# Attention probability staging: eight rotating fp16 high/low buffers between the scalar and vector engines and the transposing DMAs

A Trainium2 kernel in raw Bass, reviewed for correctness before it was run.

## The reference

~~~python
import numpy as np
import jax
import jax.numpy as jnp
def _softmax(x, axis=-1):
    return jax.nn.softmax(x, axis=axis)
def _gelu(x):
    return jax.nn.gelu(x, approximate=True)
def _silu(x):
    return jax.nn.silu(x)
def _sigmoid(x):
    return jax.nn.sigmoid(x)
def _layernorm(x, axis=-1, eps=1e-05):
    m = jnp.mean(x, axis=axis, keepdims=True)
    v = jnp.var(x, axis=axis, keepdims=True)
    return (x - m) / jnp.sqrt(v + eps)
def _scatter_add(tgt, idx, src, axis=0):
    return tgt.at[idx].add(src)
def _segment_sum(src, seg, n):
    return jax.ops.segment_sum(src, seg, n)
kernel_name = 'mk_seq_preln_d1_jaxref_r8_e99c20'
def setup_inputs(seed: int=0):
    np.random.seed(seed)
    _w = jnp.asarray
    def _L0_attn_setup():
        import jax, jax.numpy as jnp
        import numpy as np
        B, S, H = (1, 256, 512)
        NH = 32
        Q_LORA, KV_LORA = (192, 64)
        QK_NOPE, QK_ROPE = (128, 64)
        Q_HEAD = QK_NOPE + QK_ROPE
        V_HEAD = 128
        key = jax.random.key(seed)
        ks = jax.random.split(key, 12)
        def lin(k, out_d, in_d):
            s = 1.0 / np.sqrt(in_d)
            return jax.random.uniform(k, (out_d, in_d), jnp.float32, -s, s)
        return {'hidden_size': jax.random.normal(ks[0], (B, S, H), jnp.float32), 'Wq_c': lin(ks[1], Q_LORA, H), 'bq_c': jnp.zeros((Q_LORA,), jnp.float32), 'Wq_up': lin(ks[2], NH * Q_HEAD, Q_LORA), 'bq_up': jnp.zeros((NH * Q_HEAD,), jnp.float32), 'Wkv_c': lin(ks[3], KV_LORA + QK_ROPE, H), 'bkv_c': jnp.zeros((KV_LORA + QK_ROPE,), jnp.float32), 'Wkv_up': lin(ks[4], NH * (QK_NOPE + V_HEAD), KV_LORA), 'bkv_up': jnp.zeros((NH * (QK_NOPE + V_HEAD),), jnp.float32), 'Wo': lin(ks[5], H, V_HEAD), 'bo': jnp.zeros((H,), jnp.float32)}
    _L0_attn_in = _L0_attn_setup()
    def _L0_ffn_setup():
        import jax, jax.numpy as jnp
        import numpy as np
        import math
        D = 512
        TOKENS = (4, 256)
        P = 0.8
        def conn_dense(kernel, x):
            w = jnp.where(kernel, jnp.asarray(1.0, x.dtype), jnp.asarray(-1.0, x.dtype))
            return x @ w
        def ei_dense(x, kernel, scale, p):
            in_dim = x.shape[-1]
            ne = round(in_dim * p)
            x_exc = x[..., :ne]
            x_inh = x[..., ne:]
            xx = jnp.concatenate([x_exc, -p / (1.0 - p) * x_inh], axis=-1)
            return scale * conn_dense(kernel, xx)
        key = jax.random.key(seed)
        ks = jax.random.split(key, 4)
        x = jax.random.normal(ks[0], (*TOKENS, D), dtype=jnp.float32)
        k0 = jax.random.bernoulli(ks[1], 0.5, (D, D))
        k1 = jax.random.bernoulli(ks[2], 0.5, (D, D))
        k2 = jax.random.bernoulli(ks[3], 0.5, (D, D))
        s = jnp.asarray(1.0 / math.sqrt(D), dtype=jnp.float32)
        return {'x': x, 'k0': k0, 's0': s, 'k1': k1, 's1': s, 'k2': k2, 's2': s}
    _L0_ffn_in = _L0_ffn_setup()
    _d = {'L0_attn_hidden_size': _L0_attn_in['hidden_size'], 'L0_attn_Wq_c': _L0_attn_in['Wq_c'], 'L0_attn_bq_c': _L0_attn_in['bq_c'], 'L0_attn_Wq_up': _L0_attn_in['Wq_up'], 'L0_attn_bq_up': _L0_attn_in['bq_up'], 'L0_attn_Wkv_c': _L0_attn_in['Wkv_c'], 'L0_attn_bkv_c': _L0_attn_in['bkv_c'], 'L0_attn_Wkv_up': _L0_attn_in['Wkv_up'], 'L0_attn_bkv_up': _L0_attn_in['bkv_up'], 'L0_attn_Wo': _L0_attn_in['Wo'], 'L0_attn_bo': _L0_attn_in['bo'], 'L0_ffn_k0': _L0_ffn_in['k0'], 'L0_ffn_s0': _L0_ffn_in['s0'], 'L0_ffn_k1': _L0_ffn_in['k1'], 'L0_ffn_s1': _L0_ffn_in['s1'], 'L0_ffn_k2': _L0_ffn_in['k2'], 'L0_ffn_s2': _L0_ffn_in['s2']}
    _x0 = _d['L0_attn_hidden_size']
    _d['L0_attn_hidden_size'] = jax.random.normal(jax.random.fold_in(jax.random.key(seed), 1), (2, 1024, 512), dtype=_x0.dtype)
    del _x0
    return _d
def reference(L0_attn_hidden_size, L0_attn_Wq_c, L0_attn_bq_c, L0_attn_Wq_up, L0_attn_bq_up, L0_attn_Wkv_c, L0_attn_bkv_c, L0_attn_Wkv_up, L0_attn_bkv_up, L0_attn_Wo, L0_attn_bo, L0_ffn_k0, L0_ffn_s0, L0_ffn_k1, L0_ffn_s1, L0_ffn_k2, L0_ffn_s2):
    def _L0_attn_ref(hidden_size, Wq_c, bq_c, Wq_up, bq_up, Wkv_c, bkv_c, Wkv_up, bkv_up, Wo, bo):
        import jax, jax.numpy as jnp
        import numpy as np
        B, S, H = (1, 256, 512)
        NH = 32
        Q_LORA, KV_LORA = (192, 64)
        QK_NOPE, QK_ROPE = (128, 64)
        Q_HEAD = QK_NOPE + QK_ROPE
        V_HEAD = 128
        b, s, _ = hidden_size.shape
        q_c = hidden_size @ Wq_c.T + bq_c
        q = (q_c @ Wq_up.T + bq_up).reshape(b, s, NH, Q_HEAD).transpose(0, 2, 1, 3)
        kv = hidden_size @ Wkv_c.T + bkv_c
        kv_nope, kv_rope = (kv[..., :KV_LORA], kv[..., KV_LORA:])
        kvu = (kv_nope @ Wkv_up.T + bkv_up).reshape(b, s, NH, QK_NOPE + V_HEAD).transpose(0, 2, 1, 3)
        k_nope, v = (kvu[..., :QK_NOPE], kvu[..., QK_NOPE:])
        k_rope = jnp.broadcast_to(kv_rope[:, None, :, :], (b, NH, s, QK_ROPE))
        k = jnp.concatenate([k_nope, k_rope], axis=-1)
        scores = jnp.einsum('bhqd,bhkd->bhqk', q, k) / np.sqrt(Q_HEAD)
        attn = jax.nn.softmax(scores, axis=-1)
        o = jnp.einsum('bhqk,bhkv->bhqv', attn, v)
        out = jnp.einsum('bhsv,Hv->bsH', o, Wo) + bo
        return out
    def _L0_ffn_ref(x, k0, s0, k1, s1, k2, s2):
        import jax, jax.numpy as jnp
        import numpy as np
        import math
        D = 512
        TOKENS = (4, 256)
        P = 0.8
        def conn_dense(kernel, x):
            w = jnp.where(kernel, jnp.asarray(1.0, x.dtype), jnp.asarray(-1.0, x.dtype))
            return x @ w
        def ei_dense(x, kernel, scale, p):
            in_dim = x.shape[-1]
            ne = round(in_dim * p)
            x_exc = x[..., :ne]
            x_inh = x[..., ne:]
            xx = jnp.concatenate([x_exc, -p / (1.0 - p) * x_inh], axis=-1)
            return scale * conn_dense(kernel, xx)
        h = s0 * conn_dense(k0, x)
        h = jax.nn.relu(h) * 2.0
        h = ei_dense(h, k1, s1, P)
        h = jax.nn.relu(h) * 2.0
        return ei_dense(h, k2, s2, P)
    x = L0_attn_hidden_size
    x = x + _L0_attn_ref(_layernorm(x, axis=-1), L0_attn_Wq_c, L0_attn_bq_c, L0_attn_Wq_up, L0_attn_bq_up, L0_attn_Wkv_c, L0_attn_bkv_c, L0_attn_Wkv_up, L0_attn_bkv_up, L0_attn_Wo, L0_attn_bo)
    x = x + _L0_ffn_ref(_layernorm(x, axis=-1), L0_ffn_k0, L0_ffn_s0, L0_ffn_k1, L0_ffn_s1, L0_ffn_k2, L0_ffn_s2)
    return x
_drawn_inputs = setup_inputs
def setup_inputs(seed=0):
    import zlib
    import numpy as np
    out = dict(_drawn_inputs(seed))
    spreads = {'L0_attn_bq_c': (0.0, 0.8),
     'L0_attn_bq_up': (0.0, 0.8),
     'L0_attn_bkv_c': (0.0, 0.1),
     'L0_attn_bkv_up': (0.0, 0.1),
     'L0_attn_bo': (0.0, 0.1)}
    factors = {'L0_attn_Wq_c': 3.935, 'L0_attn_Wq_up': 3.698}
    for name, (base, spread) in spreads.items():
        noise = np.random.default_rng([zlib.crc32(name.encode()), seed]).standard_normal(out[name].shape)
        drawn = base * np.exp(spread * noise) if base else spread * noise
        out[name] = jnp.asarray(drawn.astype(out[name].dtype))
    for name, factor in factors.items():
        out[name] = (out[name] * factor).astype(out[name].dtype)
    return out
~~~

## The kernel before

This version passed the check below.

Parts that the change does not touch are left out, as marked.

~~~python
from contextlib import ExitStack
from functools import partial
import numpy as np
import concourse.bass as bass
from concourse import mybir
F32 = mybir.dt.float32
F32R = mybir.dt.float32r
F16 = mybir.dt.float16
U8 = mybir.dt.uint8
I32 = mybir.dt.int32
ACT = mybir.ActivationFunctionType
ALU = mybir.AluOpType
AX = mybir.AxisListType
ds = bass.ds
P = 128
NH = 32
NOPE, ROPE, VH = 128, 64, 128
QHEAD = NOPE + ROPE
QL, KVL = 192, 64
QB = QL - P
HID = 512
KT = HID // P
BATCH, SEQ = 2, 1024
TOK = BATCH * SEQ
TT = TOK // P
BLK = 512
NB = TOK // BLK
UN = BLK // P
KEYT = SEQ // P
NG = NB * NH
EPS = 1e-5
SCALE = float(1.0 / np.sqrt(QHEAD))
EXC = round(HID * 0.8)
INH = float(np.float32(-0.8 / (1.0 - 0.8)))
R_WK = QL
R_BK = R_WK + KVL
R_BQ = R_BK + 1
R_QR = R_BQ + 1
R_N = R_QR + 2 * ROPE
HG = 4
LIFT = float(12 * np.log(2.0))
NORM_MAX = 23.0
TINY = 1e-30
def f32(ap):
    return ap.bitcast(F32)
def prepare(nc, dram, keep):
    with ExitStack() as ctx:
        sb = lambda n, s, d=F32: ctx.enter_context(nc.sbuf_tensor(n, s, d))
        ps = lambda n: ctx.enter_context(nc.psum_tensor(n, [P, 512], F32))
        sem = lambda n: ctx.enter_context(nc.semaphore(n))
# ... lines 51 to 94 left out
        W = 66
        B0 = UN * KVL
        REACH, TERM, TOP = 3, 6, 7
# ... lines 98 to 107 left out
        def _(pool):
# ... lines 109 to 121 left out
            for j in range(3):
                c = slice(j * P, (j + 1) * P)
                nc.gpsimd.tensor_tensor(wlL[:, :, c], wl[:, :, c], f32(wlH[:, :, c]), ALU.subtract).then_inc(wlL_ready, 1)
            def scale_rope(n, i):
                pool.wait_ge(raw_in[i], 16 * n + 16)
# ... lines 127 to 129 left out
            def low_latents(n, which):
                tok = ds(n * BLK, BLK)
                for j in which:
# ... lines 133 to 135 left out
                    nc.gpsimd.tensor_tensor(keep[part + "L"][0:rows, tok], src[0:rows, :], high if j == 0 else f32(high),
                                            ALU.subtract).then_inc(latent_low, 1)
            nc.gpsimd.memset(wsum[:], 0.0).then_inc(wsum_clear, 1)
            nc.gpsimd.memset(f32(split[1][:, :, 0, :]), 0.0).then_inc(wsum_clear, 1)
# ... lines 140 to 185 left out
        def _(pe):
            mm = nc.tensor.matmul
            def turned(n, tiles):
                for t in tiles:
                    pe.wait_ge(xnL_ready, UN * n + t + 1)
# ... lines 191 to 214 left out
            def head(n):
                pe.wait_ge(const, 6)
                turned(n, range(UN))
                pe.wait_ge(wabs_ready, 1)
                for k in range(KT):
# ... lines 220 to 225 left out
            def turn(n, nxt):
# ... lines 227 to 238 left out
                else:
                    project(n, range(3))
                    turned(nxt, (0, 1))
                    absorb(n, 0)
                pe.wait_ge(n_out, n + 1)
                pe.wait_ge(proj_out, 3 * n + 2)
                if nxt is not None:
                    turned(nxt, (2, 3))
                turn_back(n)
                if nxt is not None:
# ... lines 249 to 278 left out
        def _(act):
# ... lines 280 to 282 left out
            def read_turned(n, tiles):
                for t in tiles:
                    act.wait_ge(xn_used, UN * n + t + 2)
                    nc.scalar.activation(xnH[:, :, t * P:(t + 1) * P], psT[t % 2][:].rearrange("p (k c) -> p k c", k=KT),
                                         ACT.Copy).then_inc(xnH_ready, 1)
            def read_absorbed(n, i):
                g = 2 * n + i
                act.wait_ge(absorbed, g + 1)
                act.wait_ge(split_done, g + 1)
                heads = ds(g * HG, HG)
                nc.scalar.activation(full[:, :, 0, 0:KVL], vA[:, :, 0:KVL], ACT.Copy, scale=SCALE)
                nc.scalar.activation(full[0:QB, :, 1, 0:KVL], vB[0:QB, :, 0:KVL], ACT.Copy, scale=SCALE)
                nc.scalar.activation(wcA[:, heads], vA[:, :, KVL], ACT.Copy, scale=SCALE)
                nc.scalar.activation(wcB[0:QB, heads], vB[0:QB, :, KVL], ACT.Copy, scale=SCALE)
                nc.scalar.activation(keep["beff"][0:KVL, heads], vB[QB:P, :, KVL + 1], ACT.Copy,
                                     scale=SCALE).then_inc(emptied, 1)
            def head(n):
# ... lines 300 to 302 left out
                act.wait_ge(w_in, 32)
                nc.scalar.activation(wlH[:], wl[:], ACT.Copy).then_inc(wlH_ready, 1)
                nc.scalar.activation(wabs[:, :, 0:P], wl[:, :, 0:P], ACT.Abs).then_inc(wabs_ready, 1)
                nc.scalar.activation(pbabs[:], pb[:], ACT.Abs).then_inc(wabs_ready, 1)
# ... lines 307 to 349 left out
            act.wait_ge(bsum_done, 1)
            nc.scalar.activation(bsum[0:NH, :], psA[0:NH, 0:1], ACT.Copy).then_inc(bsum_out, 1)
            act.wait_ge(bsum_out, 1)
            act.wait_ge(q_step, 2)
# ... lines 354 to 359 left out
        def _(dve):
            v = nc.vector
            def norm(n):
# ... lines 363 to 377 left out
                for t in range(UN):
                    v.tensor_scalar(xn[:, t, :], rows(t), mv[:, t, 0:1], rstd[:, t:t + 1],
                                    ALU.subtract, ALU.mult).then_inc(xn_ready, 1)
            def low_turned(n, tiles):
                for t in tiles:
                    dve.wait_ge(xnH_ready, UN * n + t + 1)
                    at = (slice(None), slice(None), slice(t * P, (t + 1) * P))
                    v.tensor_tensor(xnL[at], psT[t % 2][:].rearrange("p (k c) -> p k c", k=KT), f32(xnH[at]),
                                    ALU.subtract).then_inc(xnL_ready, 1)
            def split_absorbed(n, i):
                g = 2 * n + i
# ... lines 389 to 399 left out
                dve.wait_ge(half_done, 2 * g + 1)
                v.tensor_tensor(low, full[:, :, 0, :], f32(high), ALU.subtract)
                dve.wait_ge(half_done, 2 * g + 2)
                v.tensor_tensor(split[i][QB:P, :, 2, :], full[0:QB, :, 1, :], f32(split[i][0:QB, :, 2, :]),
                                ALU.subtract).then_inc(split_done, 1)
            def scales_of_latents():
                dve.wait_ge(bound_done, 1)
# ... lines 407 to 447 left out
                dve.wait_ge(q_step, 8)
                v.tensor_scalar(qpower[:].bitcast(I32), qpower[:].bitcast(I32), 0x7F800000, None,
                                ALU.bitwise_and).then_inc(q_step, 1)
                dve.wait_ge(q_step, 9)
                v.tensor_scalar(keep["unscale"][:], qpower[:], 2.0 ** -14, None, ALU.mult).then_inc(q_step, 1)
                dve.wait_ge(q_step, 10)
                v.reciprocal(qpower[:], keep["unscale"][:]).then_inc(q_step, 1)
                dve.wait_ge(q_step, 11)
                v.tensor_tensor(keep["qscale"][:], qpower[:], kinv[:], ALU.mult).then_inc(q_step, 1)
                dve.wait_ge(q_step, 12)
                v.tensor_scalar(keep["beff"][:], keep["beff"][:], keep["qscale"][:, 0:1], None, ALU.mult)
            def head(n):
                norm(n)
                low_turned(n, range(UN))
                scales_of_latents()
            def turn(n, nxt):
                if nxt is not None:
                    norm(nxt)
                if nxt is not None:
                    low_turned(nxt, (0, 1))
                split_absorbed(n, 0)
                if nxt is not None:
                    low_turned(nxt, (2, 3))
                split_absorbed(n, 1)
                if nxt is None:
                    dve.wait_ge(qbound_done, 1)
                    v.tensor_copy(rooted[:, 0:2], psT[0][:, 0:2]).then_inc(q_step, 1)
                    dve.wait_ge(emptied, groups + 1)
                    v.tensor_copy(wcAH[:], wcA[:]).then_inc(wc_high, 1)
                    v.tensor_copy(wcBHL[0:QB, :], wcB[0:QB, :]).then_inc(wc_high, 1)
                    dve.wait_ge(wc_high, 2)
                    v.tensor_tensor(wcAL[:], wcA[:], f32(wcAH[:]), ALU.subtract)
                    v.tensor_tensor(wcBHL[QB:P, :], wcB[0:QB, :], f32(wcBHL[0:QB, :]), ALU.subtract).then_inc(wc_ready, 1)
                dve.wait_ge(n_done, n + 1)
                four = psN[:, 0:UN * KVL].rearrange("p (u c) -> p u c", u=UN)
                kvn = keep["kvn"][:, ds(UN * n, UN), :]
                v.tensor_copy(kvn[:, :, 0:KVL], four).then_inc(n_high, 1)
                dve.wait_ge(n_high, n + 1)
                v.tensor_tensor(kvn[:, :, KVL:P], four, kvn[:, :, 0:KVL], ALU.subtract).then_inc(n_out, 1)
            turns(dve, head, turn)
            reach_of_queries()
            scale_of_queries()
            dve.wait_ge(c_done, 1)
            v.tensor_copy(keep["c_all"][:].rearrange("p (n h u) -> p n u h", n=NB, h=NH),
                          psA[:].rearrange("p (n u h) -> p n u h", n=NB, h=NH)).then_inc(c_ready, 1)
            dve.wait_ge(c_ready, 1)
            v.scalar_tensor_tensor(out=keep["c_lift"][:], in0=keep["c_all"][:], scalar=LIFT, in1=keep["c_all"][:],
                                   op0=ALU.add, op1=ALU.subtract)
SLOTS = 3
def attention(nc, dram, keep):
    with ExitStack() as ctx:
        sb = lambda n, s, d=F32: ctx.enter_context(nc.sbuf_tensor(n, s, d))
        sem = lambda n: ctx.enter_context(nc.semaphore(n))
        weff, weff_in = keep["weff"], keep["weff_in"]
        wv = [sb(f"wv{i}", [P, VH]) for i in range(2)]
        wvH, wvL = keep["wvH"], keep["wvL"]
        qef = [sb(f"qef{i}", [P, BLK]) for i in range(2)]
        qeH = [sb(f"qeH{i}", [P, BLK], F16) for i in range(3)]
        qeL = [sb(f"qeL{i}", [P, BLK], F16) for i in range(3)]
        halves = [sb(f"halves{i}", [P, 2, SEQ], F16) for i in range(UN)]
        PT = [sb(f"PT{i}", [P, 2 * KEYT, BLK], F16) for i in range(2)]
        wvs = sb("wv_scaled", [KVL, VH])
        onorm, onormH, onormL = (keep[n] for n in ("onorm", "onormH", "onormL"))
        row = [sb(f"recip_row{i}", [P, BLK]) for i in range(2)]
        mx, shift, rs, recip = (sb(n, [P, 2 * UN]) for n in ("mx", "shift", "rs", "recip"))
        row1, one2, sized = sb("row1", [P, KT, 2]), sb("one2", [P, 2]), sb("sized", [P, 2])
        bv, ones = sb("bv", [NH, VH]), sb("ones_row", [NH, BLK])
        unit = sb("unit_tile", [P, VH])
        S = ctx.enter_context(nc.psum_tensor("S", [P, SLOTS, SEQ], F32))
        O = ctx.enter_context(nc.psum_tensor("O", [P, BLK], F32))
        V = ctx.enter_context(nc.psum_tensor("V", [P, BLK], F32))
        wv_in = [sem(f"wv_in{i}") for i in range(2)]
        turned = [sem(f"turned{i}") for i in range(UN)]
        weff_next = [sem(f"weff_next{i}") for i in range(2)]
        names = ("bv_in", "ones_set", "scores_ready", "max_ready", "shift_ready", "probs_ready",
                 "high_out", "low_out", "recip_ready", "row_filled", "pv_done", "onorm_ready", "wv_done", "vsum_out",
                 "wv_split", "onorm_high", "onorm_low", "ffn_in", "row_ready", "bo_added", "projected0", "summed0",
                 "stats0", "std0_done", "rstd0_done", "sign_ready", "q_filled", "q_high", "q_copied", "q_low", "row_out")
        (bv_in, ones_set, scores_ready, max_ready, shift_ready, probs_ready, high_out, low_out,
         recip_ready, row_filled, pv_done, onorm_ready, wv_done, vsum_out,
         wv_split, onorm_high, onorm_low, ffn_in, row_ready, bo_added, projected0, summed0,
         stats0, std0_done, rstd0_done, sign_ready, q_filled, q_high, q_copied, q_low, row_out) = (sem(n) for n in names)
        ident = keep["ident"]
        projection = [V[:]] * (UN - 1) + [S[:, 0, 0:BLK]]
        block = ctx.enter_context(nc.Block())
        def steps(eng, body, after=2):
            for g in range(NG):
                body(g, g // NH, g % NH, g % 2)
            for g in range(NG, NG + after):
                body(g, NB, g - NG, g % 2)
        def exists(g):
            return 0 <= g < NG
        def turns(g, par):
            return g // 2 + 1
        @block.sync
        def _(sp):
            sp.dma_start(bv[:], dram["bv"]).then_inc(bv_in, 16)
            sp.dma_start(keep["x0"][:], dram["x"][0:BLK, :].rearrange("(t p) d -> p t d", p=P)).then_inc(ffn_in, 16)
            sp.dma_start(keep["wo"][:], dram["woT"]).then_inc(ffn_in, 16)
            sp.dma_start(keep["bo"][:], dram["bo"].partition_broadcast(P)).then_inc(ffn_in, 16)
            for j in range(3):
                sp.dma_start(keep["flags"][:, j], dram[f"k{j}"].rearrange("(k p) n -> p k n", p=P)).then_inc(ffn_in, 16)
                sp.dma_start(keep["sc"][:, j:j + 1], dram[f"s{j}"].partition_broadcast(P)).then_inc(ffn_in, 16)
            def turn(g, u, par):
                sp.wait_ge(low_out, UN * g + u + 1)
                sp.dma_start(PT[par][:, :, u * P:(u + 1) * P], halves[u][:].rearrange("p t s -> p (t s)"),
                             transpose=True).then_inc(turned[u], 16)
            def body(g, b, h, par):
                if exists(g):
                    if g >= 2:
                        sp.wait_ge(pv_done, g - 1)
                    for u in range(UN):
                        turn(g, u, par)
            steps(sp, body, after=0)
        @block.gpsimd
        def _(pool):
            copied = sem("wv_copied")
            nc.gpsimd.memset(ones[:], 1.0).then_inc(ones_set, 1)
            nc.gpsimd.memset(unit[:], 1.0).then_inc(ones_set, 1)
            pool.wait_ge(ones_set, 2)
            nc.gpsimd.tensor_scalar(unit[:], unit[:], keep["inv"][:], None, ALU.mult).then_inc(ones_set, 1)
            pool.wait_ge(ones_set, 3)
            row, row2 = keep["row"], keep["row2"]
            def rows():
                nc.gpsimd.memset(keep["eps4"][:], EPS)
                nc.gpsimd.memset(row[:], 1.0).then_inc(row_ready, 1)
                pool.wait_ge(row_ready, 1)
                nc.gpsimd.affine_select(out=row[:], in_=row[:], compare_op=ALU.is_ge, fill=INH, base=EXC - 1,
                                        pattern=[[-P, KT]], channel_multiplier=-1).then_inc(row_ready, 1)
                pool.wait_ge(row_ready, 2)
                nc.gpsimd.tensor_scalar(row2[:, :, 0], row[:], 2.0, None, ALU.mult).then_inc(row_ready, 1)
                nc.gpsimd.tensor_scalar(row2[:, :, 1], row[:], -1.0, None, ALU.mult).then_inc(row_ready, 1)
            def signed_rows():
                pool.wait_ge(sign_ready, 2)
                pool.wait_ge(row_ready, 4)
                nc.gpsimd.tensor_scalar(row1[:], row2[:], keep["sign"][:, 1:2], None, ALU.mult).then_inc(row_ready, 1)
                pool.wait_ge(row_ready, 5)
                nc.gpsimd.tensor_scalar(row1[:], row1[:], 2.0 ** -8, None, ALU.mult).then_inc(row_ready, 1)
                nc.gpsimd.tensor_scalar(one2[:, 0:1], keep["sign"][:, 0:1], 2.0, None, ALU.mult).then_inc(row_ready, 1)
                nc.gpsimd.tensor_scalar(one2[:, 1:2], keep["sign"][:, 0:1], -1.0, None, ALU.mult).then_inc(row_ready, 1)
            def weights(j, k):
                pool.wait_ge(row_ready, 8)
                twice, minus = ((one2[:, 0:1], one2[:, 1:2]), (row1[:, k, 0:1], row1[:, k, 1:2]),
                                (row2[:, k, 0:1], row2[:, k, 1:2]))[j]
                nc.gpsimd.tensor_scalar(keep[f"w{j}"][:, k, :], keep["flags"][:, j, k, :], twice, minus, ALU.mult, ALU.add)
            def biased(t):
                nc.gpsimd.tensor_tensor(keep["x0"][:, t, :], keep["x0"][:, t, :], keep["bo"][:], ALU.add).then_inc(bo_added, 1)
            ahead = {20 + t: partial(biased, t) for t in range(UN)} | {28: rows, 36: signed_rows}
            ahead |= {40 + 2 * (KT * j + k): partial(weights, j, k) for j in range(3) for k in range(KT)}
            def split_q(k):
                pool.wait_ge(q_copied, k + 1)
                nc.gpsimd.tensor_copy(qeH[k % 3][:], qef[k % 2][:]).then_inc(q_high, 1)
                pool.wait_ge(q_high, k + 1)
                nc.gpsimd.tensor_tensor(qeL[k % 3][:], qef[k % 2][:], qeH[k % 3][:], ALU.subtract).then_inc(q_low, 1)
            def load_weights(k):
                pool.wait_ge(q_filled, k - 1)
# ... lines 604 to 607 left out
            split_q(1)
            def body(g, b, h, par):
                if exists(g - 2) and exists(g - 1):
                    pool.wait_ge(onorm_ready, g - 1)
# ... lines 612 to 614 left out
                    pool.wait_ge(onorm_high, g - 1)
                    nc.gpsimd.tensor_tensor(onormL[:], onorm[0:KVL, :], f32(onormH[0:KVL, :]), ALU.subtract).then_inc(onorm_low, 1)
                if exists(g):
                    if g >= 2:
                        pool.wait_ge(wv_split, g - 1)
                    pool.dma_start(wv[par][:], dram["wv"][h]).then_inc(wv_in[par], 16)
                if exists(g + 3):
                    load_weights(g + 3)
                if exists(g - 1):
                    i = 1 - par
                    if g >= 3:
                        pool.wait_ge(wv_done, g - 2)
# ... lines 627 to 629 left out
                    pool.wait_ge(copied, 2 * g)
                    nc.gpsimd.tensor_tensor(wvL[i][:], wvs[:], f32(wvH[i][0:KVL, :]), ALU.subtract).then_inc(wv_split, 1)
                if exists(g + 2):
                    split_q(g + 2)
# ... lines 634 to 638 left out
        def _(pe):
# ... lines 640 to 654 left out
            for _ in range(8):
                mm(S[:, SLOTS - 1, 0:BLK], keep["kvTH"][:, 0:P], keep["kvTH"][:, 0:BLK], start=True, stop=True)
            pe.wait_ge(q_copied, 1)
            project_queries(1)
            def body(g, b, h, par):
                on = exists(g)
                batch = (g - 2) // NH // 2
                def scores(u):
                    t = UN * g + u
                    if u == 0:
                        pe.wait_ge(q_low, g + 1)
                    if t >= SLOTS:
                        pe.wait_ge(low_out, t - SLOTS + 1)
                    q = slice(u * P, (u + 1) * P)
                    for c in range(2):
                        keys = slice((b // 2) * SEQ + c * BLK, (b // 2) * SEQ + (c + 1) * BLK)
                        out = S[:, t % SLOTS, c * BLK:(c + 1) * BLK]
                        mm(out, qeH[g % 3][:, q], keep["kvTH"][:, keys], start=True, stop=False)
                        mm(out, qeH[g % 3][:, q], keep["kvTL"][:, keys], start=False, stop=False)
                        last = mm(out, qeL[g % 3][:, q], keep["kvTH"][:, keys], start=False, stop=True)
                    last.then_inc(scores_ready, 1)
                def values():
# ... lines 677 to 679 left out
                    for u in range(UN):
                        pe.wait_ge(turned[u], 16 * (g - 1))
                    for kt in range(KEYT):
                        mm(O[:], keep["kvn"][:, batch * KEYT + kt, :], PT[par][:, kt, :], start=(kt == 0), stop=False)
                    for kt in range(KEYT):
                        half = slice(kt % 2 * KVL, (kt % 2 + 1) * KVL)
                        last = mm(O[half, :], keep["kvn"][:, batch * KEYT + kt, 0:KVL], PT[par][:, KEYT + kt, :],
                                  start=False, stop=(kt >= KEYT - 2))
                    last.then_inc(pv_done, 1)
                def output():
                    pe.wait_ge(wv_split, g - 1)
                    pe.wait_ge(onorm_high, g - 1)
                    pe.wait_ge(onorm_low, g - 1)
                    mm(V[:], wvH[par][:], onormH[:], start=False, stop=False)
                    mm(V[:], wvH[par][0:KVL, :], onormL[:], start=False, stop=False)
                    mm(V[:], wvL[par][:], onormH[0:KVL, :], start=False, stop=h == (1 if on else 0)).then_inc(wv_done, 1)
                def project_tile(t):
                    mm(projection[t], keep["vsum"][:, t * P:(t + 1) * P], keep["wo"][:], start=True,
# ... lines 698 to 714 left out
                if g == NG:
                    pe.wait_ge(low_out, UN * NG - 1)
                    project_tile(UN - 1)
                if exists(g - 2):
                    values()
                if g == NG:
                    repeat_row(g - 1, S[:, 2, :])
                if on:
                    scores(2)
                    scores(3)
                    if h == 2 and b:
                        pe.wait_ge(vsum_out, b)
                        pe.wait_ge(ffn_in, 16 * 9)
                        project_tile(b - 1)
                    if exists(g + 2):
                        if g >= 2:
                            pe.wait_ge(onorm_ready, g - 1)
                        else:
                            pe.wait_ge(q_copied, g + 2)
                        project_queries(g + 2)
                    if h == 2:
                        if b:
                            pe.wait_ge(summed0, b)
                        else:
                            pe.wait_ge(bv_in, 16)
                            pe.wait_ge(ones_set, 1)
                        mm(V[:], bv[:], ones[:], start=True, stop=False)
                if exists(g - 2) and exists(g - 1):
                    output()
            steps(pe, body)
        @block.scalar
        def _(act):
            def copy_q(nxt):
                h, i = nxt % NH, nxt % 2
                act.wait_ge(q_filled, nxt + 1)
                if nxt >= 2:
                    act.wait_ge(q_low, nxt - 1)
                bias, factor = keep["beff"][:, h:h + 1], keep["qscale"][:, 0:1]
                nc.scalar.activation(qef[i][:], O[:], ACT.Identity, bias=bias, scale=factor).then_inc(q_copied, 1)
            nc.scalar.activation(rs[:, 0:1], keep["unscale"][:], ACT.Exp)
            copy_q(0)
            copy_q(1)
            def body(g, b, h, par):
                def exp(u):
                    t, col = UN * g + u, par * UN + u
                    act.wait_ge(shift_ready, t + 1)
                    nc.scalar.activation(S[:, t % SLOTS, :], S[:, t % SLOTS, :], ACT.Exp, bias=shift[:, col:col + 1],
                                         scale=keep["unscale"][:, 0:1],
                                         accum_out=rs[:, col:col + 1]).then_inc(probs_ready, 1)
                def high(u):
                    t = UN * g + u
                    act.wait_ge(probs_ready, t + 1)
                    if g:
                        act.wait_ge(turned[u], 16 * g)
                    nc.scalar.activation(halves[u][:, 0, :], S[:, t % SLOTS, :], ACT.Copy).then_inc(high_out, 1)
                def copy_row(out):
                    act.wait_ge(row_filled, g)
                    if g >= 3:
                        act.wait_ge(onorm_ready, g - 2)
                    nc.scalar.activation(row[1 - par][:], out, ACT.Copy).then_inc(row_out, 1)
                if exists(g):
                    for u in range(UN):
                        if u == 3 and exists(g + 2):
                            copy_q(g + 2)
                        exp(u)
                        if u == 3 and exists(g - 1):
                            copy_row(O[:])
                        high(u)
                if g == NG:
                    copy_row(S[:, 2, 0:BLK])
                    act.wait_ge(row_ready, 1)
                    act.wait_ge(stats0, 2 * UN)
                    nc.scalar.activation(keep["std0"][:], keep["mv0"][:, :, 1], ACT.Sqrt,
                                         bias=keep["eps4"][:]).then_inc(std0_done, 1)
            steps(act, body)
        @block.vector
        def _(dve):
            v = nc.vector
            def low(t):
                u = t % UN
                dve.wait_ge(high_out, t + 1)
                v.tensor_tensor(halves[u][:, 1, :], S[:, t % SLOTS, :], halves[u][:, 0, :], ALU.subtract).then_inc(low_out, 1)
            def body(g, b, h, par):
                on, one = exists(g), exists(g - 1)
                def maximum(u):
                    col, t = par * UN + u, UN * g + u
                    dve.wait_ge(scores_ready, t + 1)
                    v.reduce_max(mx[:, col:col + 1], S[:, t % SLOTS, :], AX.X, negate=True).then_inc(max_ready, 1)
                def shifted(u):
                    col = par * UN + u
                    at = slice(g * UN + u, g * UN + u + 1)
                    dve.wait_ge(max_ready, 4 * g + u + 1)
                    v.tensor_scalar(shift[:, col:col + 1], mx[:, col:col + 1], keep["unscale"][:, 0:1],
                                    keep["c_lift"][:, at], ALU.mult, ALU.add).then_inc(shift_ready, 1)
                def add_projection(t):
                    dve.wait_ge(bo_added, t + 1)
                    dve.wait_ge(projected0, t + 1)
                    v.tensor_tensor(keep["x0"][:, t, :], projection[t], keep["x0"][:, t, :], ALU.add).then_inc(summed0, 1)
                def statistics(t):
                    dve.wait_ge(summed0, t + 1)
                    v.bn_stats(keep["st0"][:, t, :], keep["x0"][:, t, :]).then_inc(stats0, 1)
                def signs():
                    sign, sc, factor = keep["sign"], keep["sc"], keep["factor"]
                    dve.wait_ge(ffn_in, 16 * 9)
                    v.tensor_scalar(sign[:], sc[:, 0:2], 0.0, 2.0, ALU.is_ge, ALU.mult).then_inc(sign_ready, 1)
                    dve.wait_ge(sign_ready, 1)
                    v.tensor_scalar(sign[:], sign[:], -1.0, None, ALU.add).then_inc(sign_ready, 1)
                    dve.wait_ge(sign_ready, 2)
                    v.tensor_tensor(sized[:], sc[:, 0:2], sign[:], ALU.mult).then_inc(sign_ready, 1)
                    dve.wait_ge(sign_ready, 3)
                    v.scalar_tensor_tensor(out=factor[:], in0=sized[:, 0:1], scalar=1024.0, in1=sized[:, 1:2], op0=ALU.mult,
                                           op1=ALU.mult).then_inc(sign_ready, 1)
                    dve.wait_ge(sign_ready, 4)
                    v.tensor_tensor(factor[:], factor[:], sc[:, 2:3], ALU.mult)
                def reciprocals():
                    dve.wait_ge(probs_ready, UN * g)
                    if g >= 3:
                        dve.wait_ge(row_filled, g - 2)
                    v.reciprocal(recip[:, (1 - par) * UN:(2 - par) * UN],
                                 rs[:, (1 - par) * UN:(2 - par) * UN]).then_inc(recip_ready, 1)
                def normalized():
                    dve.wait_ge(pv_done, g - 1)
                    dve.wait_ge(row_out, g - 1)
                    if g >= 3:
                        dve.wait_ge(onorm_low, g - 2)
                    v.tensor_tensor(onorm[:], O[:], row[par][:], ALU.mult).then_inc(onorm_ready, 1)
                if on:
                    for u in range(UN):
                        maximum(u)
                        if u == 1 and one:
                            low(UN * g - 1)
# ... lines 846 to 872 left out
                if g == NG:
# ... lines 874 to 876 left out
                    for t in range(UN):
                        v.tensor_scalar(keep["xn2"][:, t, :], keep["x0"][:, t, :], keep["mv0"][:, t, 0:1],
                                        keep["rstd0"][:, t:t + 1], ALU.subtract, ALU.mult)
                if g == NG + 1:
                    normalized()
# ... lines 882 to 884 left out
def feed_forward(nc, dram, keep):
    with ExitStack() as ctx:
        sb = lambda n, s, d=F32: ctx.enter_context(nc.sbuf_tensor(n, s, d))
        ps = lambda n: ctx.enter_context(nc.psum_tensor(n, [P, 512], F32))
        sem = lambda n: ctx.enter_context(nc.semaphore(n))
# ... lines 890 to 895 left out
        st, mv, std, rstd = sb("st4", [P, UN, 6]), sb("mv4", [P, UN, 2]), sb("std4", [P, UN]), sb("rstd4", [P, UN])
        aH = [sb(f"aH{i}", [P, KT, BLK], F16) for i in range(3)]
        aL = [sb(f"aL{i}", [P, KT, BLK], F16) for i in range(3)]
        L = [ps(f"L{i}") for i in range(4)]
        C = [ps(f"C{i}") for i in range(4)]
        x_in = [sem(f"x1_in{n}") for n in range(NB)]
        stored = [sem(f"stored{i}") for i in range(2)]
        names = ("projected", "turned", "layers_done", "last_high", "x_bo", "summed", "stats", "std4_done", "rstd4_done",
                 "normed", "high_in", "split_in", "relu_done", "split_h", "y_done", "last_ready", "last_low",
                 "last_out", "last_added")
        (projected, turned, layers_done, last_high, x_bo, summed, stats, std_done, rstd_done, normed, high_in, split_in,
         relu_done, split_h, y_done, last_ready, last_low, last_out, last_added) = (sem(n) for n in names)
        ident = keep["ident"]
# ... lines 909 to 927 left out
        def _(pool):
            nc.gpsimd.tensor_copy(onormH[:], onorm[:]).then_inc(last_high, 1)
            pool.wait_ge(last_high, 1)
            nc.gpsimd.tensor_tensor(onormL[:], onorm[0:KVL, :], f32(onormH[0:KVL, :]), ALU.subtract).then_inc(last_low, 1)
            for n in range(1, NB):
                pool.wait_ge(x_in[n], 16)
# ... lines 934 to 938 left out
        def _(pe):
# ... lines 940 to 954 left out
            def turn(n):
# ... lines 956 to 958 left out
                for k in range(KT):
                    for t in range(UN):
                        last = nc.tensor.transpose(C[k][:, t * P:(t + 1) * P], xn2[:, t, k * P:(k + 1) * P], ident[:])
                    last.then_inc(turned, 1)
            def hidden(n, layer, ready, base):
                for m in range(KT):
# ... lines 965 to 994 left out
        def _(act):
# ... lines 996 to 998 left out
            def high(n):
                for k in range(KT):
                    act.wait_ge(turned, KT * n + k + 1)
                    if n:
                        act.wait_ge(layers_done, 3 * KT * (n - 1) + KT)
                    nc.scalar.activation(aH[0][:, k, :], C[k][:], ACT.Copy).then_inc(high_in, 1)
            def relu(n, layer):
                for m in range(KT):
# ... lines 1007 to 1017 left out
        def _(dve):
            v = nc.vector
            def norm(n):
# ... lines 1021 to 1033 left out
                for t in range(UN):
                    v.tensor_scalar(xn2[:, t, :], tokens(n, t), mv[:, t, 0:1], rstd[:, t:t + 1],
                                    ALU.subtract, ALU.mult).then_inc(normed, 1)
            def low(n):
                for k in range(KT):
                    dve.wait_ge(high_in, KT * n + k + 1)
                    v.tensor_tensor(aL[0][:, k, :], C[k][:], aH[0][:, k, :], ALU.subtract).then_inc(split_in, 1)
            def split(n, layer):
                for m in range(KT):
                    dve.wait_ge(relu_done, 2 * KT * n + layer * KT + m + 1)
                    v.scalar_tensor_tensor(out=aL[layer + 1][:, m, :], in0=L[m][:], scalar=0.0, in1=aH[layer + 1][:, m, :],
                                           op0=ALU.max, op1=ALU.subtract).then_inc(split_h, 1)
            low(0)
            for n in range(NB):
# ... lines 1048 to 1063 left out
def layer(nc, dram):
    with ExitStack() as ctx:
        sb = lambda n, s, d=F32: ctx.enter_context(nc.sbuf_tensor(n, s, d))
        keep = {
# ... lines 1068 to 1072 left out
            "weff_in": [ctx.enter_context(nc.semaphore(f"weff_in{i}")) for i in range(2)],
            "beff": sb("beff", [P, NH]), "c_all": sb("c_all", [P, NG * UN]), "c_lift": sb("c_lift", [P, NG * UN]),
            "inv": sb("kv_inv", [P, 1]), "qscale": sb("q_scale", [P, 1]), "unscale": sb("unscale", [P, 1]),
            "kvTH": sb("kvTH", [P, TOK], F16), "kvTL": sb("kvTL", [P, TOK], F16), "kvn": sb("kvn", [P, TT, P], F16),
            "qaH": sb("qaH", [P, TOK], F32R), "qaL": sb("qaL", [P, TOK], F32R),
            "qbH": sb("qbH", [P, TOK], F32R), "qbL": sb("qbL", [P, TOK], F32R),
        }
        prepare(nc, dram, keep)
        keep |= {
            "w0": sb("ffn_w0", [P, KT, HID], F16), "w1": sb("ffn_w1", [P, KT, HID], F16), "w2": sb("ffn_w2", [P, KT, HID], F16),
            "sign": sb("sign", [P, 2]), "factor": sb("factor", [P, 1]), "xn2": sb("xn2", [P, UN, HID]),
            "onorm": sb("onorm", [P, BLK]),
# ... lines 1085 to 1115 left out
def kernel(**inputs):
# ... lines 1117 to 1120 left out
    dram = {n: nc.dram_tensor("in_" + n, v.shape, mybir.dt.from_np(v.dtype), kind="ExternalInput").ap()
            for n, v in arrays.items()}
    dram["out"] = nc.dram_tensor("out", (TOK, HID), F32, kind="ExternalOutput").ap()
    dram["weff"] = nc.dram_tensor("weff_scratch", (NH // HG, HG, P, 3 * P), F32, kind="Internal").ap()
    dram["weff_h"] = dram["weff"].rearrange("g h p c -> (g h) p c")
    layer(nc, dram)
    r = run_bass_kernel_spmd(nc, [{"in_" + n: v for n, v in arrays.items()}], core_ids=[0])
    return r.results[0]["out"].reshape(BATCH, SEQ, HID)
~~~

## The change

The change deepens the ring of `halves` buffers, which hold the fp16 high and low parts of the exponentiated scores, from four to eight. Each query tile `t` now uses slot `t % HB`, so the scalar engine can write the next head's probabilities while the previous head's transposes are still reading theirs. The wait before a slot is overwritten moves back accordingly, to the transpose of tile `t - HB`. The aim is to take the DMA transpose latency off the scalar engine's path without changing any arithmetic.

~~~diff
--- before.py
+++ after.py
@@ -493,8 +493,9 @@
             dve.wait_ge(c_ready, 1)
             v.scalar_tensor_tensor(out=keep["c_lift"][:], in0=keep["c_all"][:], scalar=LIFT, in1=keep["c_all"][:],
                                    op0=ALU.add, op1=ALU.subtract)
 SLOTS = 3
+HB = 8
 def attention(nc, dram, keep):
     with ExitStack() as ctx:
         sb = lambda n, s, d=F32: ctx.enter_context(nc.sbuf_tensor(n, s, d))
         sem = lambda n: ctx.enter_context(nc.semaphore(n))
@@ -503,9 +504,9 @@
         wvH, wvL = keep["wvH"], keep["wvL"]
         qef = [sb(f"qef{i}", [P, BLK]) for i in range(2)]
         qeH = [sb(f"qeH{i}", [P, BLK], F16) for i in range(3)]
         qeL = [sb(f"qeL{i}", [P, BLK], F16) for i in range(3)]
-        halves = [sb(f"halves{i}", [P, 2, SEQ], F16) for i in range(UN)]
+        halves = [sb(f"halves{i}", [P, 2, SEQ], F16) for i in range(HB)]
         PT = [sb(f"PT{i}", [P, 2 * KEYT, BLK], F16) for i in range(2)]
         wvs = sb("wv_scaled", [KVL, VH])
         onorm, onormH, onormL = (keep[n] for n in ("onorm", "onormH", "onormL"))
         row = [sb(f"recip_row{i}", [P, BLK]) for i in range(2)]
@@ -549,9 +550,9 @@
                 sp.dma_start(keep["flags"][:, j], dram[f"k{j}"].rearrange("(k p) n -> p k n", p=P)).then_inc(ffn_in, 16)
                 sp.dma_start(keep["sc"][:, j:j + 1], dram[f"s{j}"].partition_broadcast(P)).then_inc(ffn_in, 16)
             def turn(g, u, par):
                 sp.wait_ge(low_out, UN * g + u + 1)
-                sp.dma_start(PT[par][:, :, u * P:(u + 1) * P], halves[u][:].rearrange("p t s -> p (t s)"),
+                sp.dma_start(PT[par][:, :, u * P:(u + 1) * P], halves[(UN * g + u) % HB][:].rearrange("p t s -> p (t s)"),
                              transpose=True).then_inc(turned[u], 16)
             def body(g, b, h, par):
                 if exists(g):
                     if g >= 2:
@@ -763,11 +764,11 @@
                                          accum_out=rs[:, col:col + 1]).then_inc(probs_ready, 1)
                 def high(u):
                     t = UN * g + u
                     act.wait_ge(probs_ready, t + 1)
-                    if g:
-                        act.wait_ge(turned[u], 16 * g)
-                    nc.scalar.activation(halves[u][:, 0, :], S[:, t % SLOTS, :], ACT.Copy).then_inc(high_out, 1)
+                    if t >= HB:
+                        act.wait_ge(turned[(t - HB) % UN], 16 * ((t - HB) // UN + 1))
+                    nc.scalar.activation(halves[t % HB][:, 0, :], S[:, t % SLOTS, :], ACT.Copy).then_inc(high_out, 1)
                 def copy_row(out):
                     act.wait_ge(row_filled, g)
                     if g >= 3:
                         act.wait_ge(onorm_ready, g - 2)
@@ -790,11 +791,10 @@
         @block.vector
         def _(dve):
             v = nc.vector
             def low(t):
-                u = t % UN
                 dve.wait_ge(high_out, t + 1)
-                v.tensor_tensor(halves[u][:, 1, :], S[:, t % SLOTS, :], halves[u][:, 0, :], ALU.subtract).then_inc(low_out, 1)
+                v.tensor_tensor(halves[t % HB][:, 1, :], S[:, t % SLOTS, :], halves[t % HB][:, 0, :], ALU.subtract).then_inc(low_out, 1)
             def body(g, b, h, par):
                 on, one = exists(g), exists(g - 1)
                 def maximum(u):
                     col, t = par * UN + u, UN * g + u
~~~

## The check

The check is the build for the chip, then a run in the instruction-level simulator with its race detector on. The run must end, and the outputs must be finite and agree with the reference within bounds. The ways it can end:

A. it passes
B. a data race: two accesses to the same memory (SBUF, PSUM or DRAM) that nothing orders, a PSUM bank conflict among them
C. a semaphore race: a wait that different increments can meet, or an increment or clear that is not ordered with a wait and can change what the wait sees
D. deadlock or hang: instructions wait on each other for ever, whether the build finds the cycle, the simulator stops, or the run times out
E. NaN or inf turns up in an output or on the way
F. wrong values: finite, but they differ from the reference by more than the check allows
G. a read of memory that was never written or still holds another tile's data, or an access out of bounds
H. the build refuses the kernel: no space, an operand or instruction that the hardware rules do not allow, or a check of the builder such as low-precision accumulation
I. the chip stops the program with an error

## The review, before the run

**Slot indices.** `high` and `low` use `t % HB`, and SP uses `(UN * g + u) % HB`. All three are the same number because t = 4g + u. `low(t)` follows `high(t)` through `high_out >= t + 1`, and SP follows `low(t)` through `low_out >= UN * g + u + 1`. These indices and counts are safe.

**Slot reuse, by count.** `high(t)` waits for `turned[(t - HB) % UN]` at `16 * ((t - HB) // UN + 1)`. For t = 8 that is `turned[0] >= 16`, and for t = 13 it is `turned[1] >= 32`. The number is right if the increments of one `turned[u]` arrive in head order.

**Does anything still put them in head order?** This is the place that deserves the least trust. The ring has eight slots, but there are still four semaphores: `turned = [sem(f"turned{i}") for i in range(UN)]`.

Before, `high(u)` of head g waited `turned[u] >= 16 * g`. DMA (g,u) follows `low`, which follows `high`, so it could not be issued until DMA (g-1,u) had landed. One transfer at most was in flight per semaphore.

Now `high` of head g waits only for head g-2. The other guards on DMA (g,u) are:
- `sp.wait_ge(low_out, ...)` reaches ACT and DVE work, and no longer reaches the landing of DMA (g-1,u).
- `sp.wait_ge(pv_done, g - 1)` reaches PE's `values()` in body g, which waited `turned[u] >= 16 * (g - 1)`. That covers heads up to g-2, not g-1. It is skipped for g < 2.
- Being on the same SP queue does not order completions. The Trainium skill's "DMA: Bandwidth & Descriptors" page says two in-flight DMAs sharing a semaphore can fill each other's counts, and asks for one semaphore per in-flight slot.

**First instance.** DMAs (0,0) and (1,0) both add 16 to `turned[0]`. ACT's `high(8)` and PE's `values()` in body 2 both wait `turned[0] >= 16`, meaning head 0. Nothing orders the two DMAs, so head 1's increments, or a mixture of the two, can meet either wait.

The consequences would be PE reading `PT[0]` early, and ACT overwriting `halves[0]` under the transpose. The same holds for each u and each later pair of heads. In simulated time the older DMA probably lands first, so values may well be right. A detector that works on ordering should still object.

The unchanged code is careful elsewhere: `x_in` has one semaphore per block and `wv_in` has one per slot, refilled only after `wv_split`.

**PT reuse.** DMA (g,u) writes `PT[par]` after `pv_done >= g - 1`, so after head g-2 was consumed. This is sound if the `turned` waits mean what they say.

**PSUM slots.** `S[t % SLOTS]` is released by `low_out >= t - SLOTS + 1`, unchanged. ACT loses its knowledge of DMA (g-1,u). It still knows that PE finished body g-1, through `shift_ready`, `max_ready` and `scores_ready`, so `O`, `row`, `rs` and `qef` keep their ordering.

**Deadlock.** The new wait asks for an older event than the old one, so it adds no cycle. The last t is 511, which needs `turned[3] >= 16 * 126`; 128 DMAs run on it.

**Space.** Each slot is 2 x 1024 x 2 B = 4 KiB per partition, so the change adds 16 KiB. From the visible shapes, attention locals come to about 84 KB, including `halves` at 32 KiB and `PT` at 32 KiB. The kept tensors come to about 104 KB with guesses for the omitted lines. About 188 KB is under the roughly 208 KiB usable.

**Numerics, uninitialised reads, operand rules.** Dtypes, shapes and the transpose form are unchanged. Both halves of a new slot are written before SP reads it.

Chances: A 0.17, B 0.09, C 0.66, D 0.01, E 0.01, F 0.02, G 0.01, H 0.03, I 0.00.

Forecast: C

## The result

The version failed with a semaphore race.

~~~text
SemaphoreRace: PE (I-4777) waits for semaphore $155 turned0 >= 16, which can be met by SP (I-1025) (incremented it to 16) and also by SP (I-1033) (incremented it to 32): on hardware the wait may pass after either.
~~~

## The repair

A later version passed the same check. Against the failing version:

~~~diff
--- before.py
+++ after.py
@@ -512,19 +512,19 @@
         row = [sb(f"recip_row{i}", [P, BLK]) for i in range(2)]
         mx, shift, rs, recip = (sb(n, [P, 2 * UN]) for n in ("mx", "shift", "rs", "recip"))
         row1, one2, sized = sb("row1", [P, KT, 2]), sb("one2", [P, 2]), sb("sized", [P, 2])
         bv, ones = sb("bv", [NH, VH]), sb("ones_row", [NH, BLK])
         unit = sb("unit_tile", [P, VH])
         S = ctx.enter_context(nc.psum_tensor("S", [P, SLOTS, SEQ], F32))
         O = ctx.enter_context(nc.psum_tensor("O", [P, BLK], F32))
         V = ctx.enter_context(nc.psum_tensor("V", [P, BLK], F32))
         wv_in = [sem(f"wv_in{i}") for i in range(2)]
-        turned = [sem(f"turned{i}") for i in range(UN)]
+        turned = [sem(f"turned{i}") for i in range(2 * UN)]
         weff_next = [sem(f"weff_next{i}") for i in range(2)]
         names = ("bv_in", "ones_set", "scores_ready", "max_ready", "shift_ready", "probs_ready",
                  "high_out", "low_out", "recip_ready", "row_filled", "pv_done", "onorm_ready", "wv_done", "vsum_out",
                  "wv_split", "onorm_high", "onorm_low", "ffn_in", "row_ready", "bo_added", "projected0", "summed0",
                  "stats0", "std0_done", "rstd0_done", "sign_ready", "q_filled", "q_high", "q_copied", "q_low", "row_out")
         (bv_in, ones_set, scores_ready, max_ready, shift_ready, probs_ready, high_out, low_out,
          recip_ready, row_filled, pv_done, onorm_ready, wv_done, vsum_out,
          wv_split, onorm_high, onorm_low, ffn_in, row_ready, bo_added, projected0, summed0,
          stats0, std0_done, rstd0_done, sign_ready, q_filled, q_high, q_copied, q_low, row_out) = (sem(n) for n in names)
@@ -546,19 +546,19 @@
             sp.dma_start(keep["x0"][:], dram["x"][0:BLK, :].rearrange("(t p) d -> p t d", p=P)).then_inc(ffn_in, 16)
             sp.dma_start(keep["wo"][:], dram["woT"]).then_inc(ffn_in, 16)
             sp.dma_start(keep["bo"][:], dram["bo"].partition_broadcast(P)).then_inc(ffn_in, 16)
             for j in range(3):
                 sp.dma_start(keep["flags"][:, j], dram[f"k{j}"].rearrange("(k p) n -> p k n", p=P)).then_inc(ffn_in, 16)
                 sp.dma_start(keep["sc"][:, j:j + 1], dram[f"s{j}"].partition_broadcast(P)).then_inc(ffn_in, 16)
             def turn(g, u, par):
                 sp.wait_ge(low_out, UN * g + u + 1)
                 sp.dma_start(PT[par][:, :, u * P:(u + 1) * P], halves[(UN * g + u) % HB][:].rearrange("p t s -> p (t s)"),
-                             transpose=True).then_inc(turned[u], 16)
+                             transpose=True).then_inc(turned[par * UN + u], 16)
             def body(g, b, h, par):
                 if exists(g):
                     if g >= 2:
                         sp.wait_ge(pv_done, g - 1)
                     for u in range(UN):
                         turn(g, u, par)
             steps(sp, body, after=0)
         @block.gpsimd
         def _(pool):
@@ -673,19 +673,19 @@
                         mm(out, qeH[g % 3][:, q], keep["kvTH"][:, keys], start=True, stop=False)
                         mm(out, qeH[g % 3][:, q], keep["kvTL"][:, keys], start=False, stop=False)
                         last = mm(out, qeL[g % 3][:, q], keep["kvTH"][:, keys], start=False, stop=True)
                     last.then_inc(scores_ready, 1)
                 def values():
                     pe.wait_ge(row_out, g - 1)
                     if not on:
                         pe.wait_ge(onorm_ready, g - 2)
                     for u in range(UN):
-                        pe.wait_ge(turned[u], 16 * (g - 1))
+                        pe.wait_ge(turned[par * UN + u], 16 * turns(g - 2, par))
                     for kt in range(KEYT):
                         mm(O[:], keep["kvn"][:, batch * KEYT + kt, :], PT[par][:, kt, :], start=(kt == 0), stop=False)
                     for kt in range(KEYT):
                         half = slice(kt % 2 * KVL, (kt % 2 + 1) * KVL)
                         last = mm(O[half, :], keep["kvn"][:, batch * KEYT + kt, 0:KVL], PT[par][:, KEYT + kt, :],
                                   start=False, stop=(kt >= KEYT - 2))
                     last.then_inc(pv_done, 1)
                 def output():
                     pe.wait_ge(wv_split, g - 1)
@@ -760,19 +760,19 @@
                     t, col = UN * g + u, par * UN + u
                     act.wait_ge(shift_ready, t + 1)
                     nc.scalar.activation(S[:, t % SLOTS, :], S[:, t % SLOTS, :], ACT.Exp, bias=shift[:, col:col + 1],
                                          scale=keep["unscale"][:, 0:1],
                                          accum_out=rs[:, col:col + 1]).then_inc(probs_ready, 1)
                 def high(u):
                     t = UN * g + u
                     act.wait_ge(probs_ready, t + 1)
                     if t >= HB:
-                        act.wait_ge(turned[(t - HB) % UN], 16 * ((t - HB) // UN + 1))
+                        act.wait_ge(turned[(t - HB) % (2 * UN)], 16 * ((t - HB) // (2 * UN) + 1))
                     nc.scalar.activation(halves[t % HB][:, 0, :], S[:, t % SLOTS, :], ACT.Copy).then_inc(high_out, 1)
                 def copy_row(out):
                     act.wait_ge(row_filled, g)
                     if g >= 3:
                         act.wait_ge(onorm_ready, g - 2)
                     nc.scalar.activation(row[1 - par][:], out, ACT.Copy).then_inc(row_out, 1)
                 if exists(g):
                     for u in range(UN):
                         if u == 3 and exists(g + 2):
~~~

## Which parts matter

Each of these was run through the same check:

- only the part of the repair at lines 555 to 555 (from `transpose=True).then_inc(turned[u], 16)`) of the failing version: was refused by the build ("IndexError: list index out of range /   line 562, in _: steps(sp, body, after=0) /   line 536, in steps: body(g, g // NH, g % NH, g % 2)")
- only the part of the repair at lines 682 to 682 (from `pe.wait_ge(turned[u], 16 * (g - 1))`) of the failing version: was refused by the build ("IndexError: list index out of range /   line 745, in _: steps(pe, body) /   line 536, in steps: body(g, g // NH, g % NH, g % 2)")
- only the part of the repair at lines 769 to 769 (from `act.wait_ge(turned[(t - HB) % UN], 16 * ((t - HB) // UN + 1))`) of the failing version: was refused by the build ("IndexError: list index out of range /   line 790, in _: steps(act, body) /   line 536, in steps: body(g, g // NH, g % NH, g % 2)")
- the repair without its part at lines 521 to 521 (from `turned = [sem(f"turned{i}") for i in range(UN)]`) of the failing version: was refused by the build ("IndexError: list index out of range /   line 562, in _: steps(sp, body, after=0) /   line 536, in steps: body(g, g // NH, g % NH, g % 2)")
- the repair without its part at lines 682 to 682 (from `pe.wait_ge(turned[u], 16 * (g - 1))`) of the failing version: deadlocked ("DeadlockException: Deadlock detected! / simulate(): machine quiescent with 7 timeline(s) still parked — deadlock: /   core 0 I-1059: parked on SemWait { wait: SyncWait { sync_type: semaphore, id: 175, ant_name: Some("pv_done"), wait_mode: sem_ge_imm, wait_value: Some(3), wait_reg: None }, receive_overhead_ns: 0 }")
- the repair without its part at lines 769 to 769 (from `act.wait_ge(turned[(t - HB) % UN], 16 * ((t - HB) // UN + 1))`) of the failing version: deadlocked ("DeadlockException: Deadlock detected! / simulate(): machine quiescent with 21 timeline(s) still parked — deadlock: /   core 0 I-1060: parked on SemWait { wait: SyncWait { sync_type: semaphore, id: 172, ant_name: Some("low_out"), wait_mode: sem_ge_imm, wait_value: Some(17), wait_reg: None }, receive_overhead_ns: 0 }")

## Why

**The fault.** The change lets transposes of two consecutive heads be in flight together while they still count on one semaphore. The list stayed at `turned = [sem(f"turned{i}") for i in range(UN)]`, and every head's tile `u` adds 16 to `turned[u]`.

Before the change, ACT's `high(u)` of head g waited `turned[u] >= 16 * g`. The transpose of (g, u) is issued after `low_out >= UN * g + u + 1`. That needs `low(t)`, which needs `high(t)`, so transpose (g-1, u) had landed by then. One transfer at most was in flight per semaphore.

After the change, the only transpose that `high(t)` itself waits for is that of tile t - 8, which belongs to head g - 2. SP's other guard, `sp.wait_ge(pv_done, g - 1)`, also reaches back only to head g - 2 and is skipped for g < 2. Issuing from the same SP queue does not order completions.

**The message.** On PE, `pe.wait_ge(turned[u], 16 * (g - 1))` asks for 16 only at g = 2, so the reported wait is the one for head 0's tile 0. The increments to 16 and 32 are those of transposes (0, 0) and (1, 0). Their numbers, I-1025 and I-1033, differ by eight, which is four `turn` calls of one wait and one transfer each. Nothing makes the second transfer start after the first has landed, so either can meet the wait.

**The repair.** It gives each head parity its own four semaphores, and four lines must move together:
- The list grows to `2 * UN`.
- SP increments `turned[par * UN + u]`.
- PE waits on that entry at `16 * turns(g - 2, par)`.
- ACT waits on `(t - HB) % (2 * UN)`, counted per pair of heads.

Successive transfers on one semaphore are now (g-2, u) and (g, u). The later one is issued after `pv_done >= g - 1`, which PE raises after its wait for head g - 2. It also follows `low_out`, behind ACT's wait for tile t - 8. Both waits therefore precede the next increment. This supplies the missing order, so it is a cure and does not merely silence the check.

**What the part runs show.** Without the longer list, or with only the line at 555, 682 or 769, an index runs past the list and the build stops.

Without the PE line, the run deadlocks. At g = 4 SP first waits `pv_done >= 3` and only then issues head 4. In PE's body 4, `values()` waits `turned[0] >= 48` before raising `pv_done` a third time. Only heads 0 and 2 have added to `turned[0]`, so it stands at 32. The message's `pv_done` with value 3 agrees.

Without the ACT line, `high(16)` waits `turned[0] >= 48`. The third increment there is transpose (4, 0), which waits `low_out >= 17`. That needs `low(16)`, which needs `high(16)` itself. The message's `low_out` with value 17 agrees.

Leaving out only the SP increment line was not run. By the code, `turned[4]` to `turned[7]` would then never rise.

**Not part of the fault.** `HB = 8`, the eight `halves` buffers and their `% HB` indices stay as they are in the passing version.

**Not settled.** The run stopped at PE's wait. Whether ACT's wait on the same semaphores would have been reported as well is not shown. Putting back ACT's old wait for head g - 1 should also restore the order, at the cost of the overlap (not run).

## On a chip

It could do harm: the Trainium skill's "DMA: Bandwidth & Descriptors" page says a wait on a semaphore shared by two DMAs in flight can pass before the earlier one has fully landed, and reports stale data seen on trn2 for that reason. Here PE could read `PT[0]` before head 0's transpose is complete, or ACT could overwrite a `halves` slot that is still being read. Whether this kernel's timing would bring that about on a chip was not run.

## The review in hindsight

The review forecast C and named the pair that the tool reported: "DMAs (0,0) and (1,0) both add 16 to `turned[0]`", with PE's body 2 waiting for 16.

The deciding step was to accept the wait's number on the condition that the increments arrive in head order, and then ask whether anything still put them in that order. It checked each remaining guard with its reach. `low_out` no longer leads to the landing of head g - 1, `pv_done` covers heads up to g - 2 and is skipped for g < 2, and the shared queue orders no completions.

It also named ACT's wait as open to the same mixture. The tool's message names only PE's, so that half rests on the code. The space estimate relied on guesses for omitted lines. The later passing version keeps the same eight buffers, which closes that doubt.

## What to carry to other kernels

When a buffer ring is deepened, count the transfers that can now be in flight on each completion semaphore, as well as the buffers. A relaxed wait before reuse may have been the only thing that kept two DMAs on one semaphore apart. Where a wait has to tell one transfer in flight from another, give each its own semaphore, and check that the next increment is issued only after the previous transfer has landed or after every wait for it. Change the list, the increment and all waiters together: here a waiter left on the old indexing turned the race into a deadlock.
